# A change to a kernel

A Trainium2 kernel in Tile for eight cores. Each change is traced through the code before it is run; then its result is given, and at the end why.

## The inputs

From the reference program:

~~~python
kernel_name = 'mk_adj_resnorm_d2_adj_r2_5b0937'
~~~

The reference program's inputs, by name, type and shape, before any split over the cores:

~~~text
x: bfloat16 [16, 512, 128]
adj: bfloat16 [512, 512]
L0_gnn_W1: bfloat16 [256, 128]
L0_gnn_b1: bfloat16 [256]
L0_gnn_g1: bfloat16 [256]
L0_gnn_be1: bfloat16 [256]
L0_gnn_W2: bfloat16 [128, 256]
L0_gnn_b2: bfloat16 [128]
L0_gnn_g2: bfloat16 [128]
L0_gnn_be2: bfloat16 [128]
L1_gnn_alpha_train: bfloat16 [512]
L1_gnn_w: bfloat16 [128, 128]
L1_gnn_d: bfloat16 [128]
L1_gnn_fc_in_w: bfloat16 [128, 128]
L1_gnn_fc_in_b: bfloat16 [128]
~~~

## The kernel

This version passes the check below.

~~~python
import concourse.bass as bass
import concourse.tile as tile
from concourse import mybir
from math import comb
BF = mybir.dt.bfloat16
F32 = mybir.dt.float32
ALU = mybir.AluOpType
ACT = mybir.ActivationFunctionType
AX = mybir.AxisListType
EPS = 1e-5
DT = 0.125
SH = 0.125
GROUPS = [list(range(8))]
def input_shard_spec():
    return {"x": (("core_a", "core_b", "hbm"), None, None)}
def kernel(tc, ins, outs):
    nc = tc.nc
    out = outs[0]
    V, S, P, T = nc.vector, nc.scalar, nc.gpsimd, nc.tensor
    with tc.sbuf_pool(name="c", bufs=1) as sb, tc.psum_pool(name="pm", bufs=8) as pm:
        def st(shape, dt, name):
            return sb.tile(shape, dt, name=name)
        def bank(nm, dt=F32):
            return pm.tile([128, 512 if dt == F32 else 1024], dt, name=nm, tag="bank")
        wn = st([128, 128], BF, "wn")
        vec = st([8, 128], BF, "vec")
        al = st([128, 4], BF, "al")
        A = st([128, 4, 512], BF, "A")
        X = st([128, 2, 512], BF, "X")
        w1n = st([128, 2, 128], BF, "w1n")
        w2n = st([128, 256], BF, "w2n")
        fcw = st([128, 128], BF, "fcw")
        ident = st([128, 128], BF, "ident")
        ident2 = st([128, 128], BF, "ident2")
        dI = st([128, 128], BF, "dI")
        ones = st([128, 128], BF, "ones")
        mones = st([128, 1], BF, "mones")
        Cb = st([128, 128], BF, "Cb")
        ex1 = st([128, 2, 3], F32, "ex1")
        ex2 = st([128, 3], F32, "ex2")
        ev1 = st([128, 8, 6], F32, "ev1")
        ev2 = st([128, 8, 3], F32, "ev2")
        GX2 = st([128, 8, 4, 64], BF, "GX2")
        GX3 = st([128, 8, 4, 64], BF, "GX3")
        G3 = st([128, 4, 512], BF, "G3")
        every = [st([128, 8, 512], BF, f"every{b}") for b in range(2)]
        pid = nc.tensor.partition_id()
        coefs = sorted({comb(k, j) for k in range(8) for j in range(k + 1)})
        sid = {c: st([128, 128], BF, f"sid{c}") for c in coefs + [9]}
        fcs = {c: st([128, 128], BF, f"fcs{c}") for c in sorted({comb(8, j) for j in range(9)})}
        with tc.collective(replica_groups=GROUPS, shared_outs=[ev1[:], ev2[:], GX2[:], GX3[:], every[0][:], every[1][:]], sems=6) as cc, \
                tc.manual_schedule():
            S.preload_act_table_set("natural_log_exp_and_others")
            adj = ins["adj"].rearrange("(p k) m -> p k m", k=4)
            nc.sync.dma_start(A[:, 0:2, :], adj[:, 0:2, :])
            nc.scalar.dma_start(A[:, 2:4, :], adj[:, 2:4, :])
            nc.sync.dma_start(X[:], ins["x"].rearrange("b (p k) d -> p b (k d)", k=4))
            nc.sync.dma_start(w1n[:], ins["L0_gnn_W1"].rearrange("(c p) d -> p c d", c=2))
            nc.sync.dma_start(al[:], ins["L1_gnn_alpha_train"].rearrange("(p k) -> p k", k=4))
            nc.sync.dma_start(wn[:], ins["L1_gnn_w"][:, :])
            nc.sync.dma_start(vec[4:5, :], ins["L1_gnn_d"][:].unsqueeze(0))
            nc.sync.dma_start(vec[0:2, :], ins["L0_gnn_g1"].rearrange("(c p) -> c p", c=2))
            nc.sync.dma_start(vec[2:4, :], ins["L0_gnn_be1"].rearrange("(c p) -> c p", c=2))
            nc.sync.dma_start(vec[5:6, :], ins["L1_gnn_fc_in_b"][:].unsqueeze(0))
            nc.sync.dma_start(vec[6:7, :], ins["L0_gnn_g2"][:].unsqueeze(0))
            nc.sync.dma_start(vec[7:8, :], ins["L0_gnn_be2"][:].unsqueeze(0))
            V.memset(ones[:], 1.0)
            V.memset(mones[:], -1.0)
            V.memset(ex1[:], 1.0)
            V.memset(ex2[:], 1.0)
            eps = st([128, 1], F32, "eps")
            V.memset(eps[:], EPS)
            shb = st([128, 1], F32, "shb")
            V.memset(shb[:], SH)
            P.affine_select(out=ident[:], in_=ones[:], compare_op=ALU.is_equal, fill=0.0, base=0,
                            pattern=[[-1, 128]], channel_multiplier=1)
            nc.gpsimd.dma_start(fcw[:], ins["L1_gnn_fc_in_w"][:, :])
            nc.gpsimd.dma_start(w2n[:], ins["L0_gnn_W2"][:, :])
            wide = ones[:].unsqueeze(1).to_broadcast([128, 4, 128])
            warm_bank = bank("warm0")
            def warm(n):
                for _ in range(n):
                    T.matmul(warm_bank[:], lhsT=ones[:], rhs=wide, start=True, stop=True)
            warm(5)
            A4 = A[:].rearrange("p k (q j) -> p k j q", j=4)
            rs = st([128, 4], F32, "rs")
            junkA = st([128, 512], BF, "junkA")
            Ad = st([128, 4, 128], BF, "Ad")
            dps = bank("dps")
            ats = [bank(f"at{j}", BF) for j in range(4)]
            V.tensor_scalar(Cb[:], ident[:], 1.0 / 128, None, ALU.subtract)
            V.tensor_scalar(dI[:], ident[:], DT, None, ALU.mult)
            V.tensor_scalar(ident2[:], ident[:], 2.0, None, ALU.mult)
            sl = list(sid)
            for c in sl[:10]:
                V.tensor_scalar(sid[c][:], Cb[:], DT * c, None, ALU.mult)
            for k in range(4):
                P.affine_select(out=Ad[:, k, :], in_=A4[:, k, k, :], compare_op=ALU.is_equal, fill=0.0, base=0,
                                pattern=[[-1, 128]], channel_multiplier=1)
                if k % 2 == 0:
                    S.activation(junkA[:], A[:, k, :], ACT.Copy, accum_out=rs[:, k:k + 1])
                else:
                    V.tensor_reduce(rs[:, k:k + 1], A[:, k, :], AX.X, ALU.add)
            first = [True]
            def colsum(k):
                for j in range(4):
                    T.matmul(dps[:, j:j + 1], lhsT=A4[:, k, j, :], rhs=ones[:, 0:1], start=first[0], stop=False,
                             skip_group_check=True)
                    first[0] = False
            def tposeA(j, k):
                T.transpose(ats[j][:, k * 128:(k + 1) * 128], A4[:, k, j, :], ident[:])
            for k in range(2):
                colsum(k)
                for j in range(4):
                    tposeA(j, k)
            for k in range(2, 4):
                colsum(k)
            for j in range(4):
                T.matmul(dps[:, j:j + 1], lhsT=Ad[:, j, :], rhs=mones[:], start=False, stop=True, skip_group_check=True)
            for j in range(4):
                for k in range(2, 4):
                    tposeA(j, k)
            deg = st([128, 4], F32, "deg")
            dinv = st([128, 4], F32, "dinv")
            V.scalar_tensor_tensor(deg[:], dps[:, 0:4], 1.0, rs[:], ALU.add, ALU.add)
            S.activation(deg[:], deg[:], ACT.Ln)
            S.activation(dinv[:], deg[:], ACT.Exp, scale=-0.5)
            AT = st([128, 4, 512], BF, "AT")
            S.copy(AT[:, 0, :], ats[0][:, 0:512])
            ab = st([128, 4], F32, "ab")
            S.activation(ab[:], al[:], ACT.Exp, scale=-1.0)
            S.copy(AT[:, 1, :], ats[1][:, 0:512])
            S.copy(AT[:, 2, :], ats[2][:, 0:512])
            Xs = st([128, 2, 4, 128], BF, "Xs")
            Xv = X[:].rearrange("p b (k d) -> p b k d", k=4)
            dR = st([128, 4, 128], BF, "dR")
            for k in range(4):
                V.tensor_scalar(Xs[:, 0, k, :], Xv[:, 0, k, :], dinv[:, k:k + 1], None, ALU.mult)
            V.tensor_copy(AT[:, 3, :], ats[3][:, 0:512])
            for k in range(4):
                V.tensor_scalar(dR[:, k, :], ident[:], dinv[:, k:k + 1], None, ALU.mult)
            V.tensor_scalar(ab[:], ab[:], 1.0, 2.0 / DT, ALU.add, ALU.mult)
            for k in range(4):
                V.tensor_scalar(Xs[:, 1, k, :], Xv[:, 1, k, :], dinv[:, k:k + 1], None, ALU.mult)
            V.reciprocal(ab[:], ab[:])
            G = st([128, 4, 512], BF, "G")
            G4 = G[:].rearrange("p k (q j) -> p k j q", j=4)
            for k in range(4):
                P.tensor_tensor(A4[:, k, k, :], A4[:, k, k, :], ident[:], ALU.subtract)
            for k in (3, 2):
                P.tensor_scalar(G[:, k, :], A[:, k, :], ab[:, k:k + 1], None, ALU.mult)
            drow = st([128, 512], F32, "drow")
            aggT = st([128, 2, 512], BF, "aggT")
            wT = st([128, 128], BF, "wT")
            w1T = st([128, 256], BF, "w1T")
            tp = bank("tp", BF)
            T.transpose(tp[:, 256:384], w1n[:, 0, :], ident[:])
            T.transpose(tp[:, 384:512], w1n[:, 1, :], ident[:])
            T.transpose(tp[:, 0:128], wn[:], ident[:])
            S.copy(w1T[:], tp[:, 256:512])
            agg = [bank("agg0")]
            def agg_id(b):
                for j in range(4):
                    T.matmul(agg[b][:, j * 128:(j + 1) * 128], lhsT=Xs[:, b, j, :], rhs=ident[:],
                             start=(j == 0), stop=False, skip_group_check=True)
            def agg_mm(b, j):
                T.matmul(agg[b][:], lhsT=Xs[:, b, j, :], rhs=AT[:, j, :], start=False, stop=(j == 3), skip_group_check=True)
            agg_id(0)
            for j in range(4):
                agg_mm(0, j)
            drp = bank("drp")
            T.matmul(drp[:], lhsT=ones[:], rhs=dR[:].rearrange("p k q -> p (k q)"), start=True, stop=True)
            S.copy(drow[:], drp[:])
            for k in (0, 1):
                S.activation(G[:, k, :], A[:, k, :], ACT.Copy, scale=ab[:, k:k + 1])
            V.tensor_tensor(aggT[:, 0, :], agg[0][:], drow[:], ALU.mult)
            agg.append(bank("agg1"))
            agg_id(1)
            for j in range(4):
                agg_mm(1, j)
            h1 = {}
            bs = st([128, 2, 2, 6], F32, "bs")
            def do_w1(b):
                for c in range(2):
                    h1[c, b] = bank(f"h1{c}{b}")
                    T.matmul(h1[c, b][:], lhsT=w1T[:, c * 128:(c + 1) * 128], rhs=aggT[:, b, :], start=True, stop=True)
            do_w1(0)
            V.tensor_tensor(aggT[:, 1, :], agg[1][:], drow[:], ALU.mult)
            s512 = st([128, 2], F32, "s512")
            junk1 = st([128, 512], BF, "junk1")
            S.activation(junk1[:], h1[0, 0][:], ACT.Copy, accum_out=s512[:, 0:1])
            S.activation(junk1[:], h1[0, 0][:], ACT.Square, accum_out=s512[:, 1:2])
            V.bn_stats(bs[:, 1, 0, :], h1[1, 0][:])
            do_w1(1)
            tv = bank("tv", BF)
            T.transpose(tv[:, 0:8], vec[:], ident[0:8, 0:8])
            T.transpose(tv[:, 512:640], w2n[:, 0:128], ident[:])
            T.transpose(tv[:, 640:768], w2n[:, 128:256], ident[:])
            xtp = bank("xtp", BF)
            for b in range(2):
                for k in range(4):
                    T.transpose(xtp[:, b * 512 + k * 128:b * 512 + (k + 1) * 128], Xv[:, b, k, :], ident[:])
            V.bn_stats(bs[:, 0, 1, :], h1[0, 1][:])
            b3 = st([128, 9], F32, "b3")
            nm = st([128, 1], F32, "nm")
            V.memset(b3[:, 0:1], 512.0)
            V.tensor_scalar(b3[:, 1:2], s512[:, 0:1], 1.0 / 512, None, ALU.mult)
            V.tensor_scalar(nm[:], s512[:, 0:1], -1.0 / 512, None, ALU.mult)
            V.tensor_copy(b3[:, 3:9], bs[:, 0, 1, :])
            V.scalar_tensor_tensor(b3[:, 2:3], nm[:], s512[:, 0:1], s512[:, 1:2], ALU.mult, ALU.add)
            V.bn_stats(bs[:, 1, 1, :], h1[1, 1][:])
            V.bn_aggr(ex1[:, 0, 1:3], b3[:])
            V.bn_aggr(ex1[:, 1, 1:3], bs[:, 1].rearrange("p b s -> p (b s)"))
            inc1 = cc.remote_dma_broadcast_einops(ev1[:], ex1[:].rearrange("p c s -> p (c s)"),
                                                  remote_sem=cc.sems[0], repeat="R p f -> S p R f")
            cc.wait_inc(cc.sems[0], inc1, acquire=[ev1[:]])
            vc = st([128, 8], F32, "vc")
            V.tensor_copy(vc[:], tv[:, 0:8])
            V.tensor_copy(wT[:], tp[:, 0:128])
            dc = st([128, 1], F32, "dc")
            V.tensor_scalar(dc[:], vc[:, 4:5], 0.0, 1.0, ALU.max, ALU.min)
            wTd = st([128, 128], BF, "wTd")
            V.tensor_scalar(wTd[:], wT[:], dc[:], None, ALU.mult)
            xT = st([128, 2, 512], BF, "xT")
            S.copy(xT[:].rearrange("p b n -> p (b n)"), xtp[:])
            w2T = st([128, 256], BF, "w2T")
            S.copy(w2T[:], tv[:, 512:768])
            GT = st([128, 4, 512], BF, "GT")
            gs = st([128, 2, 4, 64], BF, "gs")
            wp = bank("wp")
            T.matmul(wp[:, 0:128], lhsT=wT[:], rhs=wTd[:], start=True, stop=True)
            gts = [bank(f"gt{h}", BF) for h in range(2)]
            for h in range(2):
                for jj in range(2):
                    for k in range(4):
                        o = jj * 512 + k * 128
                        T.transpose(gts[h][:, o:o + 128], G4[:, k, h * 2 + jj, :], ident[:])
            D = st([128, 128], BF, "D")
            V.scalar_tensor_tensor(D[:], wp[:, 0:128], DT, dI[:], ALU.mult, ALU.subtract)
            S.copy(GT[:, 0:2, :].rearrange("p j n -> p (j n)"), gts[0][:])
            V.tensor_copy(GT[:, 2:4, :].rearrange("p j n -> p (j n)"), gts[1][:])
            Pq = st([128, 10, 128], BF, "Pq")
            D2 = st([128, 128], BF, "D2")
            def Pk(k):
                return Pq[:, k if k < 4 else k + 1, :]
            P.tensor_copy(Pk(0), Cb[:])
            p1 = wp
            T.matmul(p1[:, 128:256], lhsT=ident[:], rhs=Cb[:], start=True, stop=False, skip_group_check=True)
            T.matmul(p1[:, 128:256], lhsT=D[:], rhs=Cb[:], start=False, stop=True, skip_group_check=True)
            T.matmul(p1[:, 256:384], lhsT=ident2[:], rhs=D[:], start=False, stop=False, skip_group_check=True)
            T.matmul(p1[:, 256:384], lhsT=D[:], rhs=D[:], start=False, stop=True, skip_group_check=True)
            def gpow(i):
                gp = bank(f"gp{i}")
                for j in range(4):
                    for k in range(4):
                        rhs = GT[:, k, bass.ds(pid * 64, 64)] if i == 0 else gs[:, 0, k, :]
                        T.matmul(gp[:, j * 64:(j + 1) * 64], lhsT=G4[:, k, j, :], rhs=rhs, start=(k == 0), stop=(k == 3))
                return gp
            gp0 = gpow(0)
            S.copy(Pk(1), p1[:, 128:256])
            S.copy(D2[:], p1[:, 256:384])
            mv1 = st([128, 2, 2], F32, "mv1")
            s1 = st([128, 2], F32, "s1")
            t1 = st([128, 2], F32, "t1")
            for c in range(2):
                V.bn_aggr(mv1[:, c, :], ev1[:, :, 3 * c:3 * c + 3])
            S.activation(s1[:], mv1[:, :, 1], ACT.Ln, bias=eps[:])
            S.activation(s1[:], s1[:], ACT.Exp, scale=-0.5)
            S.copy(gs[:, 0, :, :].rearrange("p j c -> p (j c)"), gp0[:, 0:256])
            V.tensor_tensor(s1[:], s1[:], vc[:, 0:2], ALU.mult)
            V.scalar_tensor_tensor(t1[:, 1:2], mv1[:, 1, 0:1], s1[:, 1:2], vc[:, 3:4], ALU.mult, ALU.subtract)
            V.scalar_tensor_tensor(t1[:, 0:1], mv1[:, 0, 0:1], s1[:, 0:1], vc[:, 2:3], ALU.mult, ALU.subtract, reverse1=True)
            hT = st([128, 2, 2, 512], BF, "hT")
            o2 = {}
            bs2 = st([128, 2, 6], F32, "bs2")
            def relu(b):
                V.tensor_scalar(hT[:, 1, b, :], h1[1, b][:], s1[:, 1:2], t1[:, 1:2], ALU.mult, ALU.max)
                S.activation(hT[:, 0, b, :], h1[0, b][:], ACT.Relu, bias=t1[:, 0:1], scale=s1[:, 0:1])
            def do_w2(b):
                o2[b] = bank(f"o2{b}")
                for c in (0, 1):
                    T.matmul(o2[b][:], lhsT=w2T[:, c * 128:(c + 1) * 128], rhs=hT[:, c, b, :], start=(c == 0), stop=(c == 1))
            p2 = bank("p2")
            T.matmul(p2[:, 0:256], lhsT=ident[:], rhs=Pq[:, 0:2, :], start=True, stop=False, skip_group_check=True)
            T.matmul(p2[:, 0:256], lhsT=D2[:], rhs=Pq[:, 0:2, :], start=False, stop=True, skip_group_check=True)
            T.matmul(p2[:, 256:384], lhsT=ident2[:], rhs=D2[:], start=False, stop=False, skip_group_check=True)
            T.matmul(p2[:, 256:384], lhsT=D2[:], rhs=D2[:], start=False, stop=True, skip_group_check=True)
            gp1 = gpow(1)
            relu(0)
            do_w2(0)
            relu(1)
            S.copy(Pq[:, 2:5, :].rearrange("p k e -> p (k e)"), p2[:, 0:384])
            S.copy(gs[:, 1, :, :].rearrange("p j c -> p (j c)"), gp1[:, 0:256])
            do_w2(1)
            p3 = bank("p3")
            p3o = p3[:].rearrange("p (k e) -> p k e", k=4)
            T.matmul(p3o, lhsT=ident[:], rhs=Pq[:, 0:4, :], start=True, stop=False)
            T.matmul(p3o, lhsT=Pq[:, 4, :], rhs=Pq[:, 0:4, :], start=False, stop=True)
            V.bn_stats(bs2[:, 0, :], o2[0][:])
            S.copy(Pq[:, 5:9, :].rearrange("p k e -> p (k e)"), p3[:])
            V.bn_stats(bs2[:, 1, :], o2[1][:])
            V.bn_aggr(ex2[:, 1:3], bs2[:].rearrange("p b s -> p (b s)"))
            inc2 = cc.remote_dma_broadcast_einops(ev2[:], ex2[:], remote_sem=cc.sems[1], repeat="R p f -> S p R f")
            cc.wait_inc(cc.sems[1], inc2, acquire=[ev2[:]])
            incg2 = cc.remote_dma_broadcast_einops(GX2[:].rearrange("p r j c -> p r (j c)"), gs[:, 0].rearrange("p j c -> p (j c)"),
                                                   remote_sem=cc.sems[2], repeat="R p f -> S p R f")
            cc.wait_inc(cc.sems[2], incg2, acquire=[GX2[:]])
            incg3 = cc.remote_dma_broadcast_einops(GX3[:].rearrange("p r j c -> p r (j c)"), gs[:, 1].rearrange("p j c -> p (j c)"),
                                                   remote_sem=cc.sems[3], repeat="R p f -> S p R f")
            cc.wait_inc(cc.sems[3], incg3, acquire=[GX3[:]])
            fm = st([128, 1], F32, "fm")
            fb = st([128, 1], F32, "fb")
            V.tensor_reduce(fm[:], fcw[:], AX.X, ALU.add)
            V.tensor_scalar(fb[:], vc[:, 5:6], 1.0 / SH, None, ALU.mult)
            V.tensor_tensor(fm[:], fb[:], fm[:], ALU.subtract)
            V.tensor_scalar(fm[:], fm[:], 1.0 / 128, None, ALU.mult)
            for c in fcs:
                V.tensor_scalar(fcs[c][:], fcw[:], fm[:], float(c), ALU.add, ALU.mult)
            for c in sl[10:]:
                V.tensor_scalar(sid[c][:], Cb[:], DT * c, None, ALU.mult)
            p4 = bank("p4")
            T.matmul(p4[:, 0:128], lhsT=ident[:], rhs=Pk(4), start=True, stop=False)
            T.matmul(p4[:, 0:128], lhsT=Pq[:, 4, :], rhs=Pk(4), start=False, stop=True)
            S.copy(Pk(8), p4[:, 0:128])
            z = {}
            for b in range(2):
                for h in range(2):
                    z[b, h] = bank(f"z{b}{h}")
            for b in range(2):
                for k in range(4):
                    T.matmul(z[b, k // 2][:, (k % 2) * 128:(k % 2 + 1) * 128], lhsT=xT[:, b, k * 128:(k + 1) * 128], rhs=Cb[:],
                             start=(k % 2 == 0), stop=False, skip_group_check=True)
            M = st([128, 9, 128], BF, "M")
            def do_M(i, eng):
                mp = bank(f"mp{i}")
                for jj in range(3):
                    j = 3 * i + jj
                    o = mp[:, jj * 128:(jj + 1) * 128]
                    T.matmul(o, lhsT=fcs[comb(8, j)][:], rhs=Pk(8 - j), start=(jj == 0), stop=(j == 8), skip_group_check=True)
                    for q in range(0, 8 - j):
                        cq = comb(q + j, j)
                        if j == 0 and q == 0:
                            cq = 9
                        T.matmul(o, lhsT=sid[cq][:], rhs=Pk(q), start=False, stop=(q == 7 - j), skip_group_check=True)
                (V.tensor_copy if eng is V else S.copy)(M[:, 3 * i:3 * i + 3, :].rearrange("p j e -> p (j e)"), mp[:, 0:384])
            do_M(2, S)
            do_M(1, S)
            mv2 = st([128, 2], F32, "mv2")
            s2 = st([128, 1], F32, "s2")
            t2 = st([128, 1], F32, "t2")
            V.bn_aggr(mv2[:], ev2[:])
            S.activation(s2[:], mv2[:, 1:2], ACT.Ln, bias=eps[:])
            S.activation(s2[:], s2[:], ACT.Exp, scale=-0.5)
            V.tensor_tensor(s2[:], s2[:], vc[:, 6:7], ALU.mult)
            V.scalar_tensor_tensor(t2[:], mv2[:, 0:1], s2[:], vc[:, 7:8], ALU.mult, ALU.subtract, reverse1=True)
            oT = st([128, 2, 512], BF, "oT")
            V.tensor_scalar(oT[:, 0, :], o2[0][:], s2[:], t2[:], ALU.mult, ALU.add)
            S.activation(oT[:, 1, :], o2[1][:], ACT.Identity, bias=t2[:], scale=s2[:])
            def do_z(b):
                for k in range(4):
                    T.matmul(z[b, k // 2][:, (k % 2) * 128:(k % 2 + 1) * 128], lhsT=oT[:, b, k * 128:(k + 1) * 128], rhs=Cb[:],
                             start=False, stop=True, skip_group_check=True)
            def layernorm(zd, za, dst, shift, nm):
                nd, na = len(zd), len(za)
                ss = st([128, nd + na], F32, f"ss{nm}")
                b6 = st([128, nd, 6], F32, f"b6{nm}")
                mvd = st([128, nd, 2], F32, f"mv{nm}")
                ja = st([128, 128], BF, f"ja{nm}")
                for g in range(max(nd, na)):
                    if g < nd:
                        V.bn_stats(b6[:, g, :], zd[g])
                    if g < na:
                        S.activation(ja[:], za[g], ACT.Square, accum_out=ss[:, nd + g:nd + g + 1])
                for g in range(nd):
                    V.bn_aggr(mvd[:, g, :], b6[:, g, :])
                S.activation(ss[:, nd:nd + na], ss[:, nd:nd + na], ACT.Ln, bias=eps[:], scale=1.0 / 128)
                S.activation(ss[:, 0:nd], mvd[:, :, 1], ACT.Ln, bias=eps[:])
                S.activation(ss[:], ss[:], ACT.Exp, scale=-0.5)
                for g in range(max(nd, na)):
                    if g < nd:
                        if shift:
                            V.tensor_scalar(dst(g), zd[g], ss[:, g:g + 1], SH, ALU.mult, ALU.add)
                        else:
                            V.tensor_scalar(dst(g), zd[g], ss[:, g:g + 1], None, ALU.mult)
                    if g < na:
                        if shift:
                            S.activation(dst(nd + g), za[g], ACT.Identity, bias=shb[:], scale=ss[:, nd + g:nd + g + 1])
                        else:
                            S.activation(dst(nd + g), za[g], ACT.Copy, scale=ss[:, nd + g:nd + g + 1])
            def blk(t, i):
                return t[:, i * 128:(i + 1) * 128]
            y = st([128, 2, 4, 128], BF, "y")
            do_z(0)
            do_z(1)
            do_M(0, V)
            for b in range(2):
                layernorm([blk(z[b, 0], 0), blk(z[b, 0], 1)], [blk(z[b, 1], 0), blk(z[b, 1], 1)],
                          lambda g: y[:, b, g, :], True, f"a{b}")
            for j in range(4):
                P.tensor_copy(G3[:, j, :].rearrange("p (r c) -> p r c", r=8), GX3[:, :, j, :])
            U = st([128, 3, 2, 512], BF, "U")
            def do_u(i, b):
                up = bank(f"u{i}{b}")
                for j in range(4):
                    rhs = GT[:, j, :] if i == 1 else GX2[:, :, j, :]
                    T.matmul(up[:], lhsT=y[:, b, j, :], rhs=rhs, start=(j == 0), stop=(j == 3))
                if i == 1:
                    V.tensor_copy(U[:, i, b, :], up[:])
                else:
                    S.copy(U[:, i, b, :], up[:])
            def do_yT(b):
                yp = bank(f"yp{b}", BF)
                for k in range(4):
                    T.transpose(yp[:, k * 128:(k + 1) * 128], y[:, b, k, :], ident[:])
                V.tensor_copy(U[:, 0, b, :], yp[:, 0:512])
            Zp = {}
            Zs = {}
            def reg(stage, b, k):
                t = Zp[stage, b, k // 2]
                return blk(t, k % 2)
            def do_m(stage, b, ks=range(4)):
                for h in range(2):
                    if 2 * h in ks:
                        Zp[stage, b, h] = bank(f"Z{stage}{b}{h}")
                for k in ks:
                    for i in range(3):
                        T.matmul(reg(stage, b, k), lhsT=U[:, i, b, k * 128:(k + 1) * 128], rhs=M[:, 3 * stage + i, :],
                                 start=(k % 2 == 0 and i == 0), stop=(stage == 2 and i == 2), skip_group_check=True)
            def do_app(stage, b, ks=range(4)):
                for k in ks:
                    for j in range(4):
                        T.matmul(reg(stage, b, k), lhsT=G3[:, j, k * 128:(k + 1) * 128], rhs=Zs[stage + 1, b][:, j, :], start=False, stop=(j == 3),
                                 skip_group_check=True)
            def evac(stage, b):
                zs = Zs[stage, b] = st([128, 4, 128], BF, f"Zs{stage}{b}")
                V.tensor_copy(zs[:, 0:2, :].rearrange("p k e -> p (k e)"), Zp[stage, b, 0][:, 0:256])
                S.copy(zs[:, 2:4, :].rearrange("p k e -> p (k e)"), Zp[stage, b, 1][:, 0:256])
            o_sb = [st([128, 4, 128], BF, f"o_sb{b}") for b in range(2)]
            ov = out.rearrange("(r b) (p k) d -> p r b (k d)", b=2, k=4)
            def finish(b):
                layernorm([reg(0, b, 0), reg(0, b, 1)], [reg(0, b, 2), reg(0, b, 3)], lambda g: o_sb[b][:, g, :], False, f"b{b}")
                inc = cc.remote_dma_broadcast_einops(every[b][:], o_sb[b][:].rearrange("p k d -> p (k d)"),
                                                     remote_sem=cc.sems[4 + b], repeat="R p f -> S p R f")
                cc.wait_inc(cc.sems[4 + b], inc, acquire=[every[b][:]])
            def store(b):
                nc.sync.dma_start(ov[:, 0:4, b, :], every[b][:, 0:4, :])
                nc.sync.dma_start(ov[:, 4:8, b, :], every[b][:, 4:8, :])
            do_u(1, 0)
            do_yT(0)
            do_u(2, 0)
            do_u(1, 1)
            do_m(2, 0)
            evac(2, 0)
            do_yT(1)
            do_u(2, 1)
            do_m(1, 0)
            do_app(1, 0)
            evac(1, 0)
            do_m(2, 1)
            evac(2, 1)
            do_m(0, 0)
            do_app(0, 0)
            finish(0)
            do_m(1, 1)
            do_app(1, 1)
            evac(1, 1)
            do_m(0, 1)
            do_app(0, 1)
            finish(1)
            store(0)
            store(1)
~~~

## The check

Each version is built for the chip and then run in the instruction-level simulator with its race detector on. The run must end, and the outputs must be finite and agree with the reference within bounds. A version can fail by a data race, a semaphore race, a deadlock, NaN or inf, wrong values, a read of memory that it has not written, or a refusal by the build. The simulator fills memory that was never written with NaN and refuses most reads of bytes that still belong to an earlier tile. Tile gives a tile its slot at its first write; tiles of one tag take their slots in the order in which the code first writes them, while other ready work may be reordered; a deadlock over slots is found when the kernel is built. The race detector takes semaphore waits and drains, with what follows from them, as order. Queue order serves between TensorE's matmuls and transposes, except in the row-tile case below; on another engine it does not order a compute instruction's write after an earlier compute instruction's read, whatever the distance. It also counts as data races, when nothing orders them, two engines on one PSUM bank and 32-partition quadrant, reads included; two matmuls from different row tiles of one tiling mode into one bank and quadrant; and two Pool instructions in which different Q7 cores both read or both write the same 16 partitions, the cores being counted from each operand's start partition. A wait on an engine's compute instruction covers its earlier compute instructions. Most reads of SBUF or PSUM bytes last written under another tensor's name are refused, padding included.

## Change 1, to the kernel above

~~~diff
--- before.py
+++ after.py
@@ -1,6 +1,8 @@
 import concourse.bass as bass
 import concourse.tile as tile
 from concourse import mybir
+from concourse.kernels.custom_comms.operand import DstId, get_peer_info, remote_transfer
+from concourse.libnrt import ArmIdentity
 from math import comb
 BF = mybir.dt.bfloat16
 F32 = mybir.dt.float32
@@ -11,6 +13,7 @@
 DT = 0.125
 SH = 0.125
 GROUPS = [list(range(8))]
+BY_LOGICAL = {ArmIdentity(k, n=128).logical: ArmIdentity(k, n=128).pa for k in range(128)}
 def input_shard_spec():
     return {"x": (("core_a", "core_b", "hbm"), None, None)}
 def kernel(tc, ins, outs):
@@ -48,7 +51,7 @@
         coefs = sorted({comb(k, j) for k in range(8) for j in range(k + 1)})
         sid = {c: st([128, 128], BF, f"sid{c}") for c in coefs + [9]}
         fcs = {c: st([128, 128], BF, f"fcs{c}") for c in sorted({comb(8, j) for j in range(9)})}
-        with tc.collective(replica_groups=GROUPS, shared_outs=[ev1[:], ev2[:], GX2[:], GX3[:], every[0][:], every[1][:]], sems=6) as cc, \
+        with tc.collective(replica_groups=GROUPS, shared_outs=[ev1[:], ev2[:], GX2[:], GX3[:], every[0][:], every[1][:]], sems=7) as cc, \
                 tc.manual_schedule():
             S.preload_act_table_set("natural_log_exp_and_others")
             adj = ins["adj"].rearrange("(p k) m -> p k m", k=4)
@@ -77,11 +80,11 @@
             nc.gpsimd.dma_start(fcw[:], ins["L1_gnn_fc_in_w"][:, :])
             nc.gpsimd.dma_start(w2n[:], ins["L0_gnn_W2"][:, :])
             wide = ones[:].unsqueeze(1).to_broadcast([128, 4, 128])
-            warm_bank = bank("warm0")
-            def warm(n):
+            def warm(n, nm):
+                wb = bank(nm)
                 for _ in range(n):
-                    T.matmul(warm_bank[:], lhsT=ones[:], rhs=wide, start=True, stop=True)
-            warm(5)
+                    T.matmul(wb[:], lhsT=ones[:], rhs=wide, start=True, stop=True)
+            warm(5, "w0")
             A4 = A[:].rearrange("p k (q j) -> p k j q", j=4)
             rs = st([128, 4], F32, "rs")
             junkA = st([128, 512], BF, "junkA")
@@ -126,23 +129,23 @@
             S.activation(deg[:], deg[:], ACT.Ln)
             S.activation(dinv[:], deg[:], ACT.Exp, scale=-0.5)
             AT = st([128, 4, 512], BF, "AT")
-            S.copy(AT[:, 0, :], ats[0][:, 0:512])
+            for j in range(3):
+                S.copy(AT[:, j, :], ats[j][:, 0:512])
             ab = st([128, 4], F32, "ab")
             S.activation(ab[:], al[:], ACT.Exp, scale=-1.0)
-            S.copy(AT[:, 1, :], ats[1][:, 0:512])
-            S.copy(AT[:, 2, :], ats[2][:, 0:512])
             Xs = st([128, 2, 4, 128], BF, "Xs")
             Xv = X[:].rearrange("p b (k d) -> p b k d", k=4)
             dR = st([128, 4, 128], BF, "dR")
             for k in range(4):
                 V.tensor_scalar(Xs[:, 0, k, :], Xv[:, 0, k, :], dinv[:, k:k + 1], None, ALU.mult)
-            V.tensor_copy(AT[:, 3, :], ats[3][:, 0:512])
             for k in range(4):
                 V.tensor_scalar(dR[:, k, :], ident[:], dinv[:, k:k + 1], None, ALU.mult)
+            V.tensor_copy(AT[:, 3, :], ats[3][:, 0:512])
             V.tensor_scalar(ab[:], ab[:], 1.0, 2.0 / DT, ALU.add, ALU.mult)
-            for k in range(4):
+            V.tensor_scalar(Xs[:, 1, 0, :], Xv[:, 1, 0, :], dinv[:, 0:1], None, ALU.mult)
+            V.reciprocal(ab[:], ab[:])
+            for k in range(1, 4):
                 V.tensor_scalar(Xs[:, 1, k, :], Xv[:, 1, k, :], dinv[:, k:k + 1], None, ALU.mult)
-            V.reciprocal(ab[:], ab[:])
             G = st([128, 4, 512], BF, "G")
             G4 = G[:].rearrange("p k (q j) -> p k j q", j=4)
             for k in range(4):
@@ -157,7 +160,6 @@
             T.transpose(tp[:, 256:384], w1n[:, 0, :], ident[:])
             T.transpose(tp[:, 384:512], w1n[:, 1, :], ident[:])
             T.transpose(tp[:, 0:128], wn[:], ident[:])
-            S.copy(w1T[:], tp[:, 256:512])
             agg = [bank("agg0")]
             def agg_id(b):
                 for j in range(4):
@@ -166,11 +168,14 @@
             def agg_mm(b, j):
                 T.matmul(agg[b][:], lhsT=Xs[:, b, j, :], rhs=AT[:, j, :], start=False, stop=(j == 3), skip_group_check=True)
             agg_id(0)
-            for j in range(4):
+            for j in range(2):
                 agg_mm(0, j)
             drp = bank("drp")
             T.matmul(drp[:], lhsT=ones[:], rhs=dR[:].rearrange("p k q -> p (k q)"), start=True, stop=True)
+            for j in range(2, 4):
+                agg_mm(0, j)
             S.copy(drow[:], drp[:])
+            S.copy(w1T[:], tp[:, 256:512])
             for k in (0, 1):
                 S.activation(G[:, k, :], A[:, k, :], ACT.Copy, scale=ab[:, k:k + 1])
             V.tensor_tensor(aggT[:, 0, :], agg[0][:], drow[:], ALU.mult)
@@ -227,14 +232,14 @@
             S.copy(w2T[:], tv[:, 512:768])
             GT = st([128, 4, 512], BF, "GT")
             gs = st([128, 2, 4, 64], BF, "gs")
-            wp = bank("wp")
-            T.matmul(wp[:, 0:128], lhsT=wT[:], rhs=wTd[:], start=True, stop=True)
             gts = [bank(f"gt{h}", BF) for h in range(2)]
             for h in range(2):
                 for jj in range(2):
                     for k in range(4):
                         o = jj * 512 + k * 128
                         T.transpose(gts[h][:, o:o + 128], G4[:, k, h * 2 + jj, :], ident[:])
+            wp = bank("wp")
+            T.matmul(wp[:, 0:128], lhsT=wT[:], rhs=wTd[:], start=True, stop=True)
             D = st([128, 128], BF, "D")
             V.scalar_tensor_tensor(D[:], wp[:, 0:128], DT, dI[:], ALU.mult, ALU.subtract)
             S.copy(GT[:, 0:2, :].rearrange("p j n -> p (j n)"), gts[0][:])
@@ -318,6 +323,7 @@
                 V.tensor_scalar(fcs[c][:], fcw[:], fm[:], float(c), ALU.add, ALU.mult)
             for c in sl[10:]:
                 V.tensor_scalar(sid[c][:], Cb[:], DT * c, None, ALU.mult)
+            warm(3, "w1")
             p4 = bank("p4")
             T.matmul(p4[:, 0:128], lhsT=ident[:], rhs=Pk(4), start=True, stop=False)
             T.matmul(p4[:, 0:128], lhsT=Pq[:, 4, :], rhs=Pk(4), start=False, stop=True)
@@ -342,9 +348,14 @@
                         if j == 0 and q == 0:
                             cq = 9
                         T.matmul(o, lhsT=sid[cq][:], rhs=Pk(q), start=False, stop=(q == 7 - j), skip_group_check=True)
+                if eng is None:
+                    return mp
                 (V.tensor_copy if eng is V else S.copy)(M[:, 3 * i:3 * i + 3, :].rearrange("p j e -> p (j e)"), mp[:, 0:384])
+            def evac_M(i, mp):
+                V.tensor_copy(M[:, 3 * i:3 * i + 3, :].rearrange("p j e -> p (j e)"), mp[:, 0:384])
             do_M(2, S)
-            do_M(1, S)
+            mp1 = do_M(1, None)
+            warm(4, "w2")
             mv2 = st([128, 2], F32, "mv2")
             s2 = st([128, 1], F32, "s2")
             t2 = st([128, 1], F32, "t2")
@@ -392,10 +403,11 @@
             y = st([128, 2, 4, 128], BF, "y")
             do_z(0)
             do_z(1)
-            do_M(0, V)
+            mp0 = do_M(0, None)
             for b in range(2):
                 layernorm([blk(z[b, 0], 0), blk(z[b, 0], 1)], [blk(z[b, 1], 0), blk(z[b, 1], 1)],
                           lambda g: y[:, b, g, :], True, f"a{b}")
+            evac_M(1, mp1)
             for j in range(4):
                 P.tensor_copy(G3[:, j, :].rearrange("p (r c) -> p r c", r=8), GX3[:, :, j, :])
             U = st([128, 3, 2, 512], BF, "U")
@@ -416,16 +428,17 @@
             Zp = {}
             Zs = {}
             def reg(stage, b, k):
-                t = Zp[stage, b, k // 2]
-                return blk(t, k % 2)
+                if (stage, b) == (0, 1):
+                    return blk(Zp[stage, b, k], 0)
+                return blk(Zp[stage, b, k // 2], k % 2)
             def do_m(stage, b, ks=range(4)):
-                for h in range(2):
-                    if 2 * h in ks:
-                        Zp[stage, b, h] = bank(f"Z{stage}{b}{h}")
+                own = (stage, b) == (0, 1)
                 for k in ks:
+                    if own or k % 2 == 0:
+                        Zp[stage, b, k if own else k // 2] = bank(f"Z{stage}{b}{k}")
                     for i in range(3):
                         T.matmul(reg(stage, b, k), lhsT=U[:, i, b, k * 128:(k + 1) * 128], rhs=M[:, 3 * stage + i, :],
-                                 start=(k % 2 == 0 and i == 0), stop=(stage == 2 and i == 2), skip_group_check=True)
+                                 start=((own or k % 2 == 0) and i == 0), stop=(stage == 2 and i == 2), skip_group_check=True)
             def do_app(stage, b, ks=range(4)):
                 for k in ks:
                     for j in range(4):
@@ -437,18 +450,28 @@
                 S.copy(zs[:, 2:4, :].rearrange("p k e -> p (k e)"), Zp[stage, b, 1][:, 0:256])
             o_sb = [st([128, 4, 128], BF, f"o_sb{b}") for b in range(2)]
             ov = out.rearrange("(r b) (p k) d -> p r b (k d)", b=2, k=4)
-            def finish(b):
-                layernorm([reg(0, b, 0), reg(0, b, 1)], [reg(0, b, 2), reg(0, b, 3)], lambda g: o_sb[b][:, g, :], False, f"b{b}")
-                inc = cc.remote_dma_broadcast_einops(every[b][:], o_sb[b][:].rearrange("p k d -> p (k d)"),
-                                                     remote_sem=cc.sems[4 + b], repeat="R p f -> S p R f")
-                cc.wait_inc(cc.sems[4 + b], inc, acquire=[every[b][:]])
-            def store(b):
-                nc.sync.dma_start(ov[:, 0:4, b, :], every[b][:, 0:4, :])
-                nc.sync.dma_start(ov[:, 4:8, b, :], every[b][:, 4:8, :])
+            def gather(b, lo, hi, sem):
+                src = o_sb[b][:].rearrange("p k d -> p (k d)")[:, lo:hi]
+                for arm in tc.SwitchCoreId([mybir.EngineType.Pool], n=128):
+                    r = arm.logical % 8
+                    pa0 = BY_LOGICAL[arm.logical - r]
+                    if r:
+                        peer = get_peer_info(arm.pa, pa0)
+                        cc.remote_dma_fused([remote_transfer(
+                            dst_ids=[DstId(rid=pa0.rid, pnc=pa0.pnc)], dma_engine_mask=peer.peer_dma_mask,
+                            remote_sem=cc.sems[sem].sem, src=src, dst=every[b][:, r, lo:hi])])
+                    else:
+                        total = 0
+                        for q in range(1, 8):
+                            total += bin(get_peer_info(BY_LOGICAL[arm.logical + q], pa0).peer_dma_mask).count("1")
+                        cc.wait_inc(cc.sems[sem], total, acquire=[every[b][:, :, lo:hi]], expected_ns=1500)
+                nc.sync.dma_start(ov[:, 0, b, lo:hi], src)
+                nc.sync.dma_start(ov[:, 1:8, b, lo:hi], every[b][:, 1:8, lo:hi])
             do_u(1, 0)
             do_yT(0)
             do_u(2, 0)
             do_u(1, 1)
+            evac_M(0, mp0)
             do_m(2, 0)
             evac(2, 0)
             do_yT(1)
@@ -460,12 +483,14 @@
             evac(2, 1)
             do_m(0, 0)
             do_app(0, 0)
-            finish(0)
+            layernorm([reg(0, 0, 0), reg(0, 0, 1)], [reg(0, 0, 2), reg(0, 0, 3)], lambda g: o_sb[0][:, g, :], False, "b0")
             do_m(1, 1)
             do_app(1, 1)
             evac(1, 1)
-            do_m(0, 1)
-            do_app(0, 1)
-            finish(1)
-            store(0)
-            store(1)
+            gather(0, 0, 512, 4)
+            for h in range(2):
+                do_m(0, 1, (2 * h, 2 * h + 1))
+            for h in range(2):
+                do_app(0, 1, (2 * h, 2 * h + 1))
+                layernorm([reg(0, 1, 2 * h)], [reg(0, 1, 2 * h + 1)], lambda g: o_sb[1][:, 2 * h + g, :], False, f"b1{h}")
+                gather(1, 256 * h, 256 * h + 256, 5 + h)
~~~

### Trace

1. Hunks in order.
 - Imports and `BY_LOGICAL`: host-side tables of 128 core identities.
 - `sems=7`: indices 0 to 6.
 - `warm(n, nm)`: each call takes its own tile of tag "bank"; w0 replaces warm0.
 - AT, dR, ab and Xs reordered on ScalarE and VectorE.
 - The `w1T` copy out of `tp` moves behind the `drow` copy; `drp` goes between `agg_mm(0,1)` and `agg_mm(0,2)`.
 - `wp` is first written after `gts`.
 - `warm(3,"w1")` before p4; `warm(4,"w2")` after mp1.
 - mp1 and mp0 are evacuated later, on VectorE, by `evac_M`.
 - Stage 0, b=1 gets four banks, one per k.
 - `finish`/`store` become `gather` to one core of each group; the last normalisation is split into two halves.

2. Early slots. First writes: w0, dps, at0 to at3, tp, agg0 fill all eight. `drp` is ninth. Does anything hold w0? Its only accessors are five matmuls at the head of the TensorE queue, so its slot is free. agg1 takes the slot of dps, freed by the `deg` read. h1[0,0] and h1[1,0] follow the copies of at0 and at1; h1[0,1] and h1[1,1] follow at2 and at3. None of those copies waits on a later matmul.

3. Does the `w1T` move form a cycle? ScalarE runs `S.copy(drow[:], drp[:])`, then `S.copy(w1T[:], tp[:, 256:512])`. drp needs dR, which VectorE writes before the AT3 copy. `agg_mm(0,2)` and `agg_mm(0,3)` need AT2 and AT3, already queued ahead. `do_w1(0)` needs w1T only afterwards. It closes.

4. Middle slots. With tp and four h1 live, tv, xtp and gt0 take the slots of drp, agg0 and agg1: eight. Their last readers are `V.tensor_copy(wT[:], tp[:, 0:128])`, the vc and w2T copies, and the xT copy. None needs gt1, wp or gp0. p2 and gp1 follow the GT copies. The later o2 and p3 tiles follow the p1, gs and h1 reads, which precede their need.

5. Warm banks. At w1 the tiles that can be held are o20, o21 and p3, plus finished ones. Then p4 and z×4 follow. At mp1 the count is o20, o21, z×4, mp2, mp1: eight. w2 is ninth. What frees a slot? `do_M(2, S)` ends in an S.copy of mp2, behind the Pk(8) copy, and neither needs w2. So mp2's slot goes to w2. mp0 takes w2's slot once its matmuls end, or another free one. `ones` and `wide` were written by the first memset, and the matmul output is 512 fp32, one bank, as the Trainium skill's PSUM page limits it.

6. Delayed M. Held: z×4, mp1, mp0, with o20 and o21 freed by the oT reads. u10 and yp0 take those two. u20 and u11 need z banks or mp1: the z banks are freed by the two normalisations, mp1 by `evac_M(1, mp1)`, all ahead of the u copies on VectorE. `evac_M(0, mp0)` sits after the u11 copy and waits on no later matmul. Readers: `do_m(2,·)` uses M[6:9], copied by ScalarE; `do_m(1,0)` uses M[3:6] after `evac_M(1)`; `do_m(0,0)` uses M[0:3] after `evac_M(0)`. All written first.

7. Four Z01 banks. `do_m(0, 1, (0, 1))` creates keys 0 and 1; the next call creates 2 and 3. `reg` returns block 0 of `Zp[0,1,k]`, and `start` is true at i=0 of each k, so every bank has its own first matmul. `do_app` then adds with start=False onto set bits. For other pairs the keys stay k // 2 and `evac` reads keys 0 and 1. Slots: Z00×2 and Z11×2 at most beside four new ones, eight; the older ones go by the b0 normalisation and `evac(1,1)`.

8. Bank conflicts at the end. For h=0 VectorE reads bank k=0 and ScalarE bank k=1, while TensorE may write banks 2 and 3 for h=1. On one shared bank these accesses would collide by the Trainium skill's PSUM page if nothing ordered them; separate banks remove that. For h=1 the readers are on banks 2 and 3.

9. Late binding of `h`: `lambda g: o_sb[1][:, 2 * h + g, :]` is called inside the same trip. h=0: dst(0)→0, dst(1)→1; h=1: 2 and 3. Gather ranges 0:256 and 256:512 match. Names b10 and b11 are distinct.

10. Semaphores. `gather(0,0,512,4)`, `gather(1,0,256,5)` and `gather(1,256,512,6)` use one semaphore each, used once. The r=0 arm waits for the sum of mask bit counts over q = 1 to 7, so only all seven transfers meet it. That each transfer adds one per mask bit rests on `remote_dma_fused`, whose body is left out. Pool on r=0 waits inside each arm; peers wait on nothing from core 0 after GX3, so no cycle between cores appears.

11. Who writes `every` where? On r=0, slots 1 to 7 come from the peers; slot 0 is not read, since `nc.sync.dma_start(ov[:, 0, b, lo:hi], src)` uses o_sb directly. On r=0, `acquire` precedes the store of `every[b][:, 1:8, lo:hi]`. Ranges agree: b=0 whole, b=1 two halves.

12. On r = 1 to 7 the same two stores run, outside the switch, and nothing writes their `every[b][:, 1:8]`. Their `out` copies thus hold own rows at index 0 and unwritten bytes elsewhere. Is that a failure? It is if those copies are compared, or if a DMA read of unwritten SBUF is refused. Which core's `out` the check takes is not printed. No arithmetic reads those bytes; they go only into those cores' own copies. The group's first core alone receives a complete result, which fits an output taken there. This step stays open and is the one serious risk: it would show as NaN or as an unwritten read.

13. Remaining reorders: the reciprocal of ab still follows the add-multiply and precedes the G scaling; `wp` still precedes D and p1. SBUF growth is a few hundred bytes.

14. Weighing. Slots, banks, M readers and semaphores close by steps 2 to 10. The riskiest new access is the store of `every[b][:, 1:8, lo:hi]`: on the collecting core it closes by `cc.wait_inc(cc.sems[sem], total, acquire=[every[b][:, :, lo:hi]], expected_ns=1500)`; on the other seven it reads bytes nobody wrote. Since only the complete copy on the first core can be the intended result, the forecast leans to a pass, with NaN from the other copies as the main alternative.

Verdict before the run: it passes the check (chance of passing: 58 in 100).

### Result

The version read memory that it had not written, or went out of bounds.

~~~text
concourse.bass_interp.WorkerFailure: Worker process crashed during simulation: 3 (exit code 1), 4 (exit code 1), 5 (exit code 1), 6 (exit code 1), 7 (exit code 1), 8 (exit code 1)
Worker 3 raised RuntimeError: Attempt to read data for sbuf tensor every0_121 (id: 27) accessed memory that's uninitialized
(The other workers' errors are in this exception's `raised`, and on stderr.)
~~~

## Trying a fix

Step 12 located this fault: `every0_121` is `every[0]`, whose slots 1 to 7 no transfer fills on collecting cores' seven peers. The error list gives workers 3 to 8, without their ranks. All three gathers need the `every` store only where r is 0.

~~~diff
--- before.py
+++ after.py
@@ -466,6 +466,6 @@
                             total += bin(get_peer_info(BY_LOGICAL[arm.logical + q], pa0).peer_dma_mask).count("1")
                         cc.wait_inc(cc.sems[sem], total, acquire=[every[b][:, :, lo:hi]], expected_ns=1500)
+                        nc.gpsimd.dma_start(ov[:, 1:8, b, lo:hi], every[b][:, 1:8, lo:hi])
                 nc.sync.dma_start(ov[:, 0, b, lo:hi], src)
-                nc.sync.dma_start(ov[:, 1:8, b, lo:hi], every[b][:, 1:8, lo:hi])
             do_u(1, 0)
             do_yT(0)
~~~

The read now stands in the collecting arm, after `cc.wait_inc`, and waits for that arm's count; the other seven cores never read `every`. Pool issues it because the switch names only Pool. The wait it brings holds later Pool work on the collector, on which no peer's transfer depends. The risk is larger elsewhere: the peers' `out` stays incomplete, which fails if the check compares all eight cores, and a DMA inside the arm is new. Chance of passing: 66 in 100.

The patched version passed the check.

The run confirms that no core reads unwritten `every` in any of the three gathers and that the check accepts the collector's result; the patched version was not run on a chip. The patch cures the fault. It gives up the sync queue for the large store, whose wait now precedes the collector's later Pool stores. Each peer still stores its own rows at index 0 of `out`, so its copy stays incomplete, as in the change.

## Why change 1 failed

The deciding rule comes from the check: a DMA store's read of SBUF that the version has not written fails it, whichever core's `out` is compared. The store of `every[b][:, 1:8, lo:hi]` is itself that read. A wait in the collector's arm gives the peers no data: an access after the join waits for the largest count over the arms, and the join makes up that count on a core whose own arm announced less. Before the change, `finish` broadcast `o_sb[b]` into `every[b]` on every core and `store` followed the acquire, so the same read was covered everywhere. On a chip the store would copy stale SBUF bytes into the peers' `out`; no printed line shows whether anyone uses that copy, so harm is unclear.

The trace in hindsight. Step 12 found the read and then left it open on two questions: which core's `out` is compared, and whether a DMA read of unwritten SBUF is refused. The first was beside the point, and the check as printed answers the second. Step 14 repeated the error: it leaned to a pass and named NaN as the alternative, though the refusal comes at the read.

Step 10 spoke of Pool on r=0 waiting inside each arm. In the failing version `cc.wait_inc` holds no engine by default; this core's later accesses to the acquired buffers wait for the count. In the patched version the Pool store does wait there.

To carry over. When a broadcast to all cores becomes a gather to one, check each later read of the gathered buffer on the cores that receive nothing: where such a core still executes the read and nothing else has written those bytes there, it reads memory nobody wrote.
